# A change to a kernel

A Trainium2 kernel in raw Bass. Each change is traced through the code before it is run; then its result is given, and at the end why.

## The inputs

From the reference program:

~~~python
kernel_name = 'mk_gnn_preln_d4_gnn_r16_f4b2e1'
~~~

The reference program's inputs, by name, type and shape:

~~~text
x: float32 [6250, 128]
src: int32 [200000]
dst: int32 [200000]
edge_attr_16: float32 [200000, 16]
edge_type_8: int32 [200000]
L0_gnn_W_l: float32 [128, 128]
L0_gnn_b_l: float32 [128]
L0_gnn_W_r: float32 [128, 128]
L1_gnn_coeff: float32 [8, 2]
L1_gnn_W: float32 [3, 128, 128]
L1_gnn_h_bias: float32 [128]
L1_gnn_loop_weight: float32 [128, 128]
L2_gnn_Wq: float32 [128, 128]
L2_gnn_bq: float32 [128]
L2_gnn_Wk: float32 [128, 128]
L2_gnn_bk: float32 [128]
L2_gnn_Wv: float32 [128, 128]
L2_gnn_bv: float32 [128]
L2_gnn_We: float32 [16, 128]
L2_gnn_Wskip: float32 [128, 128]
L2_gnn_bskip: float32 [128]
L2_gnn_Wbeta: float32 [384, 1]
~~~

## The kernel

This version passes the check below. Parts that the changes do not touch are left out, as marked.

~~~python
import concourse.bass as bass
from concourse import mybir
from concourse.alu_op_type import AluOpType as ALU
from contextlib import ExitStack
F32 = mybir.dt.float32
I32 = mybir.dt.int32
U16 = mybir.dt.uint16
BF16 = mybir.dt.bfloat16
F16 = mybir.dt.float16
ACT = mybir.ActivationFunctionType
AX = mybir.AxisListType
ENGINE = mybir.EngineType
P = 128
N, D, E = 6250, 128, 200000
NB = -(-N // P)
# ... lines 16 to 18 left out
EP, EC = 125, 1600
NBIN = NB + 1
G = 8
TILES = -(-(E // P + NB) // (2 * G)) * 2 * G
GROUPS = TILES // G
ITERS = GROUPS // 2
WD = 4
WS = 3 + ED
QE = HEADS * ED
QW = D + QE + HEADS
SC = 16
CQ = EC // 4
LB = 7
GAP = 256
# ... lines 33 to 35 left out
        self.eng, self.sem, self.n = eng, sem, 0
# ... lines 37 to 40 left out
def wide(stat, rows=NB):
# ... lines 42 to 66 left out
def scatter_pool(nc, pool, table, rows, words, staged, sent):
    with pool.Fori(0, EC // (2 * SC)) as i:
        for s in range(2):
            pool.wait_ge(staged[s], i + 1)
            pool.nop(nofuse=True)
            for j in range(SC):
                pool.indirect_dma_start(table, bass.IndirectOffsetOnAxis(ap=rows[:, s, j:j + 1], axis=0),
                                        words[:, s, j, :], None).then_inc(sent[s], 16)
    for s in range(2):
        pool.wait_ge(sent[s], 16 * EC // 2)
def blocks_of(nc, engine, table, first, count):
    _, values = nc.values_load_multi_w_load_instructions(
        table[0:1, bass.ds(first, count)], engines=(engine,), min_val=0, max_val=NB - 1,
        skip_runtime_bounds_check_because="the sort writes block numbers below NB")
    return values
def build(nc, x_in, src_in, dst_in, ea_in, et_in, wl_in, bl_in, wr_in, coeff_in, w1_in, hb_in, loop_in,
          wq_in, bq_in, wk_in, bk_in, wv_in, bv_in, we_in, wskip_in, bskip_in, wbeta_in, out):
    h_tab = nc.dram_tensor("h_tab", (NB * P, D), F32).ap()
    kv_tab = nc.dram_tensor("kv_tab", (NB * P, 2 * D), F32).ap()
    by_dst = nc.dram_tensor("by_dst", (TILES * P, WD), I32).ap()
    by_src = nc.dram_tensor("by_src", (TILES * P, WS), I32).ap()
    with ExitStack() as keep:
        def sb(name, shape, dt=F32, where=keep):
            return where.enter_context(nc.sbuf_tensor(name, list(shape), dt))
# ... lines 91 to 95 left out
        place = sb("place", [P, P])
        minus = sb("minus", [P, P])
        before = sb("before", [P, P], BF16)
# ... lines 99 to 102 left out
        with ExitStack() as edges:
# ... lines 104 to 109 left out
            with ExitStack() as sums0:
                acc = sb("acc0", [P, NB, D + 1], F32, sums0)
                sum_phase(nc, "l0", acc, D + 1, place, blk_dst, by_dst, WD, h_tab)
                mean_phase(nc, acc, x, h, tmp, stat, ident, eps, wl_in, bl_in, wr_in, h_tab, edge, ea_in, by_src)
        with ExitStack() as sums1:
            acc = sb("acc1", [P, NB, 2 * D], F32, sums1)
            acc3 = acc[:].rearrange("p b c -> p (b c)")[:, 0:NB * D].rearrange("p (b c) -> p b c", c=D)
            relation_phase(nc, acc, place, minus, before, blk_dst, blk_src, by_dst, by_src, h_tab, rep)
            with ExitStack() as heads:
                qtab = sb("qtab", [P, NB, QW], F32, heads)
                skip = tmp
                project_phase(nc, acc, x, h, tmp, stat, ident, eps, w1_in, hb_in, loop_in, wq_in, bq_in, wk_in,
                              bk_in, wv_in, bv_in, we_in, wskip_in, bskip_in, kv_tab, qtab, skip)
                att = acc[:].rearrange("p b c -> p (b c)")[:, 0:NB * (D + HEADS)].rearrange(
                    "p (b c) -> p b c", c=D + HEADS)
                attend_phase(nc, acc, att, qtab, h, rep, ident, place, blk_src, by_src, kv_tab)
# ... lines 126 to 128 left out
def sort_phase(nc, x_in, src_in, dst_in, et_in, coeff_in, x, h, tmp, stat, ident, place, minus, before,
               blk_dst, blk_src, eps, edge, h_tab, by_dst, by_src):
    dst_i, srcf, dstf, row_src = edge
    with ExitStack() as own:
        sb = lambda name, shape, dt=F32: own.enter_context(nc.sbuf_tensor(name, list(shape), dt))
        sem = lambda name: own.enter_context(nc.semaphore(name))
        src_i = sb("src_i", [EP, EC], I32)
        wordf = sb("wordf", [EP, EC, WD - 1])
        row_dst = sb("row_dst", [EP, EC], I32)
# ... lines 138 to 141 left out
        onehot = [sb(f"onehot{s}", [EP, EC], BF16) for s in range(2)]
        cnt = sb("cnt", [P, EC])
        run = sb("run", [P, EC])
        int_a = sb("int_a", [P, EC], I32)
        int_b = sb("int_b", [P, EC], I32)
# ... lines 147 to 154 left out
        tint = sb("tint", [P, 2], I32)
# ... lines 156 to 159 left out
        rows = sb("rows", [EP, 2, SC], I32)
        words = sb("words", [EP, 2, SC, WD], I32)
        banks = [own.enter_context(nc.psum_tensor(f"sort_ps{s}", [P, 4, 512], F32)) for s in range(2)]
        et_i = row_dst
        pos = run
        zero = h[:].rearrange("p b d -> p (b d)").bitcast(I32)
# ... lines 166 to 168 left out
        oh_ready = [sem(f"onehot_ready{s}") for s in range(2)]
# ... lines 170 to 178 left out
        with nc.Block() as block:
            @block.sync
            def _(sp):
# ... lines 182 to 193 left out
                for table, size in ((dst_flat, ZD), (src_flat, ZS)):
                    for at in range(0, size, NB * D):
                        n = min(NB * D, size - at)
                        sp.dma_start(table[:, at:at + n], zero[:, 0:n]).then_inc(zeroed, 16)
# ... lines 198 to 201 left out
            def _(pool):
# ... lines 203 to 208 left out
                for table, size, base in ((place, P, 1), (minus, P, -1), (bins, NBIN, 0), (tile_no, TILES, 0)):
                    ch.link(nc.gpsimd.iota(table[:], pattern=[[1 if base >= 0 else -1, size]], base=base, channel_multiplier=0,
# ... lines 211 to 214 left out
                for half in range(2):
                    keep_where(lower[:, 64 * half:64 * half + 64], ALU.is_gt, 0.0, 0, [[1, 64]], -1)
# ... lines 217 to 229 left out
                scatter_pool(nc, pool, by_dst, rows, words, staged, sent)
            @block.scalar
            def _(act):
                act.wait_ge(sorted_dst, 1)
                def copies(i, s, at):
                    nc.scalar.activation(rows[:, s, :], row_dst[:, bass.ds(at, SC)], ACT.Copy)
                    nc.scalar.activation(words[:, s, :, 0:1], src_i[:, bass.ds(at, SC)].unsqueeze(2), ACT.Copy)
                    return nc.scalar.activation(words[:].bitcast(F32)[:, s, :, 1:WD], wordf[:, bass.ds(at, SC), :], ACT.Copy)
# ... lines 238 to 240 left out
            def _(dve):
                ch = Chain(dve, steps)
                for s in range(2):
                    dve.nop(nofuse=True).then_inc(oh_used[s], 1)
                    dve.nop(nofuse=True).then_inc(slot_used[s], 1)
# ... lines 246 to 250 left out
                def sort(turn, key, place_out, sign, row_out, blk):
# ... lines 252 to 254 left out
                    ch.link(nc.vector.tensor_scalar(place_out, int_b[0:EP, :].unsqueeze(2), 1.0, sign, ALU.add, ALU.mult))
                    half = NBIN // 2
                    with dve.Fori(0, half) as i:
                        for s in range(2):
                            dve.wait_ge(oh_used[s], i + (turn * 2 * half + 1))
                            nc.vector.tensor_scalar(onehot[s][:], binf[:], bins[0:EP, bass.ds(2 * i + s, 1)], None,
                                                    ALU.is_equal).then_inc(oh_ready[s], 1)
# ... lines 262 to 264 left out
                    ch.link(nc.vector.tensor_tensor_scan(run[:], cnt[:], int_b[:].bitcast(F32), 0.0, ALU.add, ALU.add))
                    ch.link(nc.vector.tensor_tensor(cnt[:], run[:], cnt[:], ALU.subtract))
                    ch.link(nc.vector.tensor_scalar(tint[:, 0:1], run[:, EC - 1:EC], float(P - 1), None, ALU.add))
# ... lines 268 to 273 left out
                    ch.link(nc.vector.tensor_scalar(int_a[:], cnt[:], tcol[:, 2:3], None, ALU.add))
# ... lines 275 to 278 left out
                    nc.vector.tensor_copy(blk[:].rearrange("p (c q) -> p c q", c=4), banks[1][0:1, :, 0:TILES // 4]).then_inc(blk_used, 1)
                    with dve.Fori(0, half) as i:
                        for s in range(2):
                            dve.wait_ge(slot_used[s], i + (turn * half + 1))
                            nc.vector.tensor_scalar(sel[s][:], ones[:, 0:EP], hilo[:, bass.ds(2 * i + s, 1)], None, ALU.mult)
                            nc.vector.tensor_scalar(onehot[s][:], binf[:], bins[0:EP, bass.ds(2 * i + s, 1)], None,
                                                    ALU.is_equal).then_inc(oh_ready[s], 1)
                        for s in range(2):
                            dve.wait_ge(oh_used[s], i + (turn * 2 * half + half + 2))
                            if s:
                                dve.wait_ge(slot_used[0], i + (turn * half + 2))
                            else:
                                dve.wait_ge(slot_used[1], i + (turn * half + 1))
                            dve.nop(nofuse=True)
                            nc.vector.copy_predicated(pos[0:EP, :].rearrange("p (c q) -> p c q", c=4),
                                                      onehot[s][:].bitcast(U16).rearrange("p (c q) -> p c q", c=4),
                                                      banks[s][0:EP, :, 0:CQ]).then_inc(slot_used[s], 1)
                    dve.wait_ge(slot_used[1], (turn + 1) * half + 1)
# ... lines 297 to 304 left out
                int_p = cnt[:].bitcast(I32)
                dve.wait_ge(et_loaded, 32)
                for b in range(BASES):
                    for r in range(RELS):
# ... lines 309 to 312 left out
                        else:
                            ch.link(nc.vector.scalar_tensor_tensor(w, is_rel, coeff[0:EP, r, b:b + 1], w, ALU.mult, ALU.add))
# ... lines 315 to 319 left out
                nc.vector.memset(tcol[:, 0:1], 0.0).then_inc(h_ready, 1)
                sort(1, src_i, srcf[:].unsqueeze(2), -1.0, row_src, blk_src)
            @block.tensor
            def _(pe):
                pe.wait_ge(consts, 1)
                half = NBIN // 2
                for turn in range(2):
                    if turn:
                        pe.wait_ge(slot_used[1], turn * half + 1)
                        pe.wait_ge(slot_used[0], turn * half + 1)
                    for c in range(4):
                        nc.tensor.matmul(banks[0][:, c, 0:CQ], twice[:, 0:P], zeros16[:], start=True, stop=False)
                    with pe.Fori(0, half) as i:
                        for s in range(2):
                            pe.wait_ge(oh_ready[s], i + turn * 2 * half + 1)
                            pe.nop(nofuse=True)
                            for c in range(4):
                                last = nc.tensor.matmul(banks[0][:, c, 0:CQ], twice[0:EP, bass.ds((P - s) - i * 2, P)],
                                                        onehot[s][:, c * CQ:(c + 1) * CQ], start=False, stop=False)
                            last.then_inc(oh_used[s], 1)
                    for c in range(4):
                        last = nc.tensor.matmul(banks[0][:, c, 0:CQ], twice[:, 0:P], zeros16[:], start=False, stop=True)
                    last.then_inc(cnt_ready, 1)
                    pe.wait_ge(tiles_ready, turn + 1)
                    nc.tensor.matmul(banks[1][:, 0, 0:1], lower[:], tcol[:, 0:1], start=True, stop=True).then_inc(base_ready, 1)
                    pe.wait_ge(reached_ready, turn + 1)
                    for c in range(4):
                        last = nc.tensor.matmul(banks[1][0:1, c, 0:TILES // 4], real[:], reached[:, c * (TILES // 4):(c + 1) * (TILES // 4)],
                                                start=True, stop=True)
                    last.then_inc(blk_ready, 1)
                    pe.wait_ge(blk_used, turn + 1)
                    pe.nop(nofuse=True)
                    with pe.Fori(0, half) as i:
                        for s in range(2):
                            pe.wait_ge(oh_ready[s], i + turn * 2 * half + half + 1)
                            pe.wait_ge(slot_used[s], i + (turn * half + 1))
                            for c in range(4):
                                cut = slice(c * CQ, (c + 1) * CQ)
                                nc.tensor.matmul(banks[s][0:EP, c, 0:CQ], before[0:EP, 0:EP], onehot[s][:, cut], start=True, stop=False)
                                last = nc.tensor.matmul(banks[s][0:EP, c, 0:CQ], sel[s][:], start[:, cut], start=False, stop=True)
                            last.then_inc(oh_used[s], 1)
def load_group(sp, table, words, g, ready):
    rows = table.rearrange("(g r) w -> g (r w)", r=P * G)
    sp.dma_start(words[:].rearrange("p j w -> p (j w)"),
                 rows[bass.ds(g, 1), :].rearrange("a (p c) -> (a p) c", p=P)).then_inc(ready, 16)
def gather_group(pool, table, words, rows, width, ready):
    for j in range(G):
        pool.indirect_dma_start(rows[:, j, 0:width], None, table,
                                bass.IndirectOffsetOnAxis(ap=words[:, j, 0:1], axis=0)).then_inc(ready, 16)
def one_hot(nc, dve_out, place, places, tiles):
    return nc.vector.tensor_tensor(dve_out, place[:].unsqueeze(1).to_broadcast([P, tiles, P]),
                                   places.to_broadcast([P, tiles, P]), ALU.is_equal)
# ... lines 372 to 432 stand in the diff
    with ExitStack() as own:
        sb = lambda name, shape, dt=F32: own.enter_context(nc.sbuf_tensor(f"l0n_{name}", list(shape), dt))
        sem = lambda name: own.enter_context(nc.semaphore(f"l0n_{name}"))
        ps = lambda name: own.enter_context(nc.psum_tensor(f"l0n_{name}", [P, LB + 1, P], F32))
        w_raw = sb("w_raw", [P, 2, D])
        wT = sb("wT", [P, 2, D])
        bias = sb("bias", [P, D])
        a7, h7 = sb("a7", [P, LB, D]), sb("h7", [P, LB, D])
        aT, hT = sb("aT", [P, LB, P]), sb("hT", [P, LB, P])
        ps_a, ps_h, ps_o = ps("ps_a"), ps("ps_h"), ps("ps_o")
        rows = sb("rows", [EP, 2, SC], I32)
        attr = [sb(f"attr{s}", [EP, SC, ED]) for s in range(2)]
        words = sb("words", [EP, 2, SC, WS], I32)
        staged = [sem(f"staged{s}") for s in range(2)]
        sent = [sem(f"sent{s}") for s in range(2)]
        attr_ready = [sem(f"attr_ready{s}") for s in range(2)]
        w_loaded, wT_ready, wT_copied, steps = sem("w_loaded"), sem("wT_ready"), sem("wT_copied"), sem("steps")
        taken, turned, copied, product, summed = sem("taken"), sem("turned"), sem("copied"), sem("product"), sem("summed")
        var_ready, root_ready, h_ready, h_stored = sem("var"), sem("root"), sem("h_ready"), sem("h_stored")
        rounds = EC // (2 * SC)
        with nc.Block() as block:
            @block.sync
            def _(sp):
                sp.dma_start(w_raw[:, 0, :], wl_in).then_inc(w_loaded, 16)
                sp.dma_start(w_raw[:, 1, :], wr_in).then_inc(w_loaded, 16)
                sp.dma_start(bias[:], bl_in.unsqueeze(0).to_broadcast([P, D])).then_inc(w_loaded, 16)
                ea = ea_in.rearrange("(p c) w -> p (c w)", p=EP)
                for s in range(2):
                    sp.dma_start(attr[s][:].rearrange("p c w -> p (c w)"),
                                 ea[:, s * SC * ED:(s + 1) * SC * ED]).then_inc(attr_ready[s], 16)
                def attributes(i):
                    for s in range(2):
                        sp.wait_ge(staged[s], i)
                        sp.dma_start(attr[s][:].rearrange("p c w -> p (c w)"),
                                     ea[:, bass.ds(i * (2 * SC * ED) + s * SC * ED, SC * ED)]).then_inc(attr_ready[s], 16)
                with sp.Fori(1, rounds // 2) as i:
                    attributes(i)
                sp.wait_ge(h_ready, 1)
                sp.dma_start(h_tab.rearrange("(b p) d -> p b d", p=P), h[:]).then_inc(h_stored, 16)
                with sp.Fori(rounds // 2, rounds) as i:
                    attributes(i)
                sp.wait_ge(h_stored, 16)
            @block.gpsimd
            def _(pool):
                scatter_pool(nc, pool, by_src, rows, words, staged, sent)
            @block.scalar
            def _(act):
                wf = words[:].bitcast(F32)
                def copies(i, s, at):
                    act.wait_ge(attr_ready[s], i * 16 + 16)
                    nc.scalar.activation(rows[:, s, :], row_src[:, bass.ds(at, SC)], ACT.Copy)
                    nc.scalar.activation(words[:, s, :, 0:1], dst_i[:, bass.ds(at, SC)].unsqueeze(2), ACT.Copy)
                    nc.scalar.activation(wf[:, s, :, 1:2], dstf[:, bass.ds(at, SC)].unsqueeze(2), ACT.Copy)
                    nc.scalar.activation(wf[:, s, :, 2:3], srcf[:, bass.ds(at, SC)].unsqueeze(2), ACT.Copy)
# ... lines 487 to 491 left out
            def _(dve):
                ch = Chain(dve, steps)
                ch.link(nc.vector.tensor_scalar(stat[:, 0, :].unsqueeze(2), acc[:, :, D:D + 1], 1.0, None, ALU.max))
                ch.link(nc.vector.reciprocal(stat[:, 1, :], stat[:, 0, :]))
                dve.nop(nofuse=True).then_inc(turned, 1)
# ... lines 497 to 499 left out
                ch.link(nc.vector.tensor_tensor(x[:], x[:], bias[:].unsqueeze(1).to_broadcast([P, NB, D]), ALU.add))
                with dve.Fori(0, NB // LB) as i:
                    here = bass.ds(i * LB, LB)
                    dve.wait_ge(turned, i + 1)
                    nc.vector.tensor_tensor(a7[:], acc[:, here, 0:D], stat[:, 1, here].unsqueeze(2).to_broadcast([P, LB, D]), ALU.mult)
# ... lines 505 to 509 left out
                    nc.vector.tensor_tensor(x[:, here, :], x[:, here, :], ps_o[:, 0:LB, :], ALU.add).then_inc(summed, 1)
                dve.wait_ge(summed, NB // LB)
# ... lines 512 to 514 left out
            def _(pe):
# ... lines 516 to 520 left out
                pe.nop(nofuse=True)
                with pe.Fori(0, NB // LB) as i:
# ... lines 523 to 532 left out
def relation_phase(nc, acc, place, minus, before, blk_dst, blk_src, by_dst, by_src, h_tab, rep):
    T2, H = 2 * G, G // 2
    with ExitStack() as own:
        sb = lambda name, shape, dt=F32: own.enter_context(nc.sbuf_tensor(f"l1_{name}", list(shape), dt))
        sem = lambda name: own.enter_context(nc.semaphore(f"l1_{name}"))
        ps = lambda name, shape: own.enter_context(nc.psum_tensor(f"l1_{name}", shape, F32))
        words_d = [sb(f"words_d{s}", [P, G, WD], I32) for s in range(2)]
        words_s = [sb(f"words_s{s}", [P, G, WS], I32) for s in range(2)]
        rows = [sb(f"rows{s}", [P, G, D]) for s in range(2)]
        msg = [sb(f"msg{s}", [P, G, 2 * D]) for s in range(2)]
        onehot = [sb(f"onehot{s}", [P, G, P]) for s in range(2)]
        apart = [sb(f"apart{q}", [P, H, P]) for q in range(2)]
# ... lines 545 to 549 left out
        sums = ps("sums", [P, G, GAP])
# ... lines 551 to 555 left out
        rows_ready = [sem(f"rows_ready{b}") for b in range(4)]
        scaled, summed, added, kept = sem("scaled"), sem("summed"), sem("added"), sem("kept")
        oh_ready, ohs_ready, ranked, firsts, picked, absent_ready = (
            sem("onehot_ready"), sem("onehot_s_ready"), sem("ranked"), sem("firsts"), sem("picked"), sem("absent_ready"))
        with nc.Block() as block:
            @block.sync
            def _(sp):
                table = by_dst.rearrange("(g r) w -> g (r w)", r=P * G)
                with sp.Fori(0, ITERS) as i:
                    for s in range(2):
                        for q in range(2):
                            sp.wait_ge(oh_ready, i * 4 + (2 * s + q + 1))
                            sp.nop(nofuse=True)
                            sp.wait_ge(scaled, i * T2 + (s * G + (q + 1) * H))
                            sp.dma_start(words_d[s][:, q * H:(q + 1) * H, :].rearrange("p j w -> p (j w)"),
                                         table[bass.ds(i * 2 + s, 1), :].rearrange("a (p c) -> (a p) c", p=P)[:, q * H * WD:(q + 1) * H * WD]
                                         ).then_inc(dready[2 * s + q], 16)
                        sp.wait_ge(picked, i * 2 + (s + 1))
                        load_group(sp, by_src, words_s[s], 2 * i + s, sready[s])
            @block.gpsimd
            def _(pool):
                with pool.Fori(0, ITERS) as i:
                    for b in range(4):
                        s, q = b // 2, b % 2
                        pool.wait_ge(dready[b], i * 16 + 16)
                        pool.wait_ge(scaled, i * T2 + (b + 1) * H)
                        pool.nop(nofuse=True)
                        for j in range(q * H, (q + 1) * H):
                            pool.indirect_dma_start(rows[s][:, j, :], None, h_tab,
                                                    bass.IndirectOffsetOnAxis(ap=words_d[s][:, j, 0:1], axis=0)).then_inc(rows_ready[b], 16)
            @block.scalar
            def _(act):
                def by_destination(i, s, q):
                    h = s % 2
                    act.wait_ge(dready[2 * h + q], i * 16 + (16 + 16 * (s // 2)))
                    act.wait_ge(oh_ready, i * 4 + (2 * s + q + 3))
                    for j in range(H):
                        last = nc.scalar.activation(apart[q][:, j, :], minus[:], ACT.Abs,
                                                    bias=words_d[h][:].bitcast(F32)[:, q * H + j, 1:2])
                    last.then_inc(apart_ready, 1)
                    act.wait_ge(apart_ready, i * 4 + (2 * s + q + 1))
                    act.wait_ge(summed, i * T2 + (s * G + (q + 1) * H))
                    nc.scalar.activation(onehot[h][:, q * H:(q + 1) * H, :], apart[q][:], ACT.Relu,
                                         bias=place[:, 0:1], scale=-1.0).then_inc(oh_ready, 1)
                def step(i, s, last=False):
                    for j in range(G):
                        if j % H == 0:
                            act.wait_ge(rows_ready[2 * s + j // H], i * (16 * H) + 16 * H)
                        if j % 2 == 0:
                            act.wait_ge(summed, i * T2 + (s * G + j + 2))
                        for b in range(BASES):
                            done = nc.scalar.activation(msg[s][:, j, b * D:(b + 1) * D], rows[s][:, j, :], ACT.Copy,
                                                        scale=words_d[s][:].bitcast(F32)[:, j, 2 + b:3 + b])
                        done.then_inc(scaled, 1)
                        if j % H == H - 1 and not last:
                            by_destination(i, s + 1, j // H)
                act.nop(nofuse=True).then_inc(oh_ready, 4)
                for q in range(2):
                    by_destination(0, 0, q)
                with act.Fori(0, ITERS - 1) as i:
                    for s in range(2):
                        step(i, s)
                step(ITERS - 1, 0)
                step(ITERS - 1, 1, last=True)
            @block.vector
            def _(dve):
                def by_source(i, s, q):
                    h, cut = s % 2, slice(q * H, (q + 1) * H)
                    if q == 0:
                        dve.wait_ge(sready[h], i * 16 + (16 + 16 * (s // 2)))
                    one_hot(nc, onehot_s[h][:, cut], minus, words_s[h][:].bitcast(F32)[:, cut, 2:3], H).then_inc(ohs_ready, 1)
# ... lines 627 to 630 left out
                def first_edges(i, s, q):
                    cut = slice(q * H, (q + 1) * H)
# ... lines 633 to 635 left out
                def step(i, s, last=False):
                    blocks_d = blocks_of(nc, ENGINE.DVE, blk_dst, i * T2 + s * G, G)
                    blocks_s = blocks_of(nc, ENGINE.DVE, blk_src, i * T2 + s * G, G)
                    dve.wait_ge(picked, i * 2 + (s + 3))
                    dve.wait_ge(kept, i * T2 + (s * G + T2))
                    nc.vector.tensor_scalar(absent[:], pick[s][:, :, 1:2], 0.0, None, ALU.is_equal).then_inc(absent_ready, 1)
                    for j in range(G):
                        t = i * T2 + (s * G + j)
                        if j % 2 == 0:
                            dve.wait_ge(summed, t + (2 + T2))
                        dve.wait_ge(added, t + T2)
                        a = acc[:, bass.ds(blocks_d[j], 1), :]
                        nc.vector.tensor_tensor(a, a, sums[:, j:j + 1, :], ALU.add).then_inc(added, 1)
                        if j == 0:
                            dve.wait_ge(absent_ready, i * 2 + (s + 1))
                        dve.wait_ge(kept, t + T2)
                        r = rep[:, bass.ds(blocks_s[j], 1), :]
                        nc.vector.scalar_tensor_tensor(r, r, absent[:, j, :], pick[s][:, j:j + 1, 0:WS - 1], ALU.mult, ALU.add).then_inc(kept, 1)
                        if j == 0:
                            dve.wait_ge(firsts, i * 4 + (2 * s + 2))
                        if last:
                            continue
                        if j < 2:
                            by_source(i, s + 1, j)
                        if j in (2, 3):
                            split_words(i, s + 1, j - 2)
                        elif j in (4, 5):
                            first_edges(i, s + 1, j - 4)
                nc.vector.memset(rep[:], 0.0).then_inc(kept, T2)
                nc.vector.memset(acc[:], 0.0).then_inc(added, T2)
                dve.nop(nofuse=True).then_inc(scaled, T2)
                dve.nop(nofuse=True).then_inc(summed, T2)
                dve.nop(nofuse=True).then_inc(picked, 2)
                dve.nop(nofuse=True).then_inc(split, 1)
# ... lines 670 to 672 left out
                with dve.Fori(0, ITERS - 1) as i:
                    for s in range(2):
                        step(i, s)
                step(ITERS - 1, 0)
                step(ITERS - 1, 1, last=True)
            @block.tensor
            def _(pe):
                def ranks(i, s):
                    for j in range(G):
                        if j % H == 0:
                            pe.wait_ge(ohs_ready, i * 4 + (2 * s + j // H + 1))
# ... lines 684 to 686 left out
                        if j % H == H - 1:
                            last.then_inc(ranked, 1)
                def picks(i, s):
                    for j in range(G):
                        if j % H == 0:
                            pe.wait_ge(firsts, i * 4 + (2 * s + j // H + 1))
                        if j == 0:
                            pe.wait_ge(split, i * 4 + (2 * s + 3))
                            pe.wait_ge(kept, i * T2 + (s * G + G))
# ... lines 696 to 699 left out
                def step(i, s, last=False):
                    for j in range(G):
                        if j == H and not last:
                            ranks(i, s + 1)
                        if j % H == 0:
                            pe.wait_ge(oh_ready, i * 4 + (2 * s + j // H + 5))
                        if j % 2 == 0:
                            pe.wait_ge(added, i * T2 + (s * G + j + 2 + G))
                        pe.wait_ge(scaled, i * T2 + (s * G + j + 1 + T2))
                        nc.tensor.matmul(sums[:, j, :], onehot[s][:, j, :], msg[s][:, j, :], start=True, stop=True).then_inc(summed, 1)
                    if not last:
                        picks(i, s + 1)
# ... lines 712 to 718 left out
def project_phase(nc, acc, x, h, tmp, stat, ident, eps, w1_in, hb_in, loop_in, wq_in, bq_in, wk_in, bk_in,
                  wv_in, bv_in, we_in, wskip_in, bskip_in, kv_tab, qtab, skip):
    QS = D + QE + D
    with ExitStack() as own:
        sb = lambda name, shape, dt=F32: own.enter_context(nc.sbuf_tensor(f"l2p_{name}", list(shape), dt))
        sem = lambda name: own.enter_context(nc.semaphore(f"l2p_{name}"))
# ... lines 725 to 739 left out
        steps, taken, turned, copied, product, summed = (sem(n) for n in ("steps", "taken", "turned", "copied", "product", "summed"))
# ... lines 741 to 744 left out
        R = NB // LB
        def first_half():
            with ExitStack() as mem:
                ps_i = [mem.enter_context(nc.psum_tensor(f"l2p_ps_i{k}", [P, LB + 1, P], F32)) for k in range(3)]
                ps_o = mem.enter_context(nc.psum_tensor("l2p_ps_o", [P, LB + 1, P], F32))
                with nc.Block() as block:
# ... lines 751 to 769 left out
                    def _(act):
                        with act.Fori(0, R) as i:
# ... lines 772 to 775 left out
                            nc.scalar.activation(in7[:, 2], acc[:, here, D:2 * D], ACT.Copy).then_inc(taken, 1)
                        norm_scalar(nc, act, stat, eps, var_ready, root_ready)
                    @block.vector
                    def _(dve):
                        ch = Chain(dve, steps)
                        dve.nop(nofuse=True).then_inc(turned, 1)
# ... lines 782 to 795 left out
                        with dve.Fori(0, R) as i:
# ... lines 797 to 802 left out
                            nc.vector.tensor_tensor(x[:, here, :], x[:, here, :], ps_o[:, 0:LB, :], ALU.add).then_inc(summed, 1)
                        dve.wait_ge(summed, R)
# ... lines 805 to 826 left out
        def second_half():
            with ExitStack() as mem:
# ... lines 829 to 831 left out
                with nc.Block() as block:
                    @block.sync
                    def _(sp):
                        rows = kv_tab.rearrange("(r b p) c -> r p b c", b=LB, p=P)
                        with sp.Fori(0, R) as i:
                            sp.wait_ge(kv_read, i * LB + (LB + 1))
                            sp.dma_start(rows[bass.ds(i, 1)].rearrange("a p b c -> (a p) b c"), acc[:, bass.ds(i * LB, LB), :]).then_inc(kv_stored, 16)
                        sp.wait_ge(kv_stored, 16 * R)
                    @block.scalar
                    def _(act):
                        for n in (turned2, kv_ready, kv_read):
                            act.nop(nofuse=True).then_inc(n, 1)
                        with act.Fori(0, R) as i:
                            act.wait_ge(turned2, i + 1)
                            nc.scalar.activation(h7[:], h[:, bass.ds(i * LB, LB), :], ACT.Copy).then_inc(taken2, 1)
# ... lines 847 to 850 left out
                    def _(dve):
                        with dve.Fori(0, R) as i:
                            for j in range(LB):
# ... lines 854 to 857 left out
                                nc.vector.tensor_tensor(skip[:, b, :], qs[:, :, D + QE:QS], bqs[:, D + QE:QS].unsqueeze(1), ALU.add).then_inc(qs_read, 1)
                                dve.wait_ge(kv_ready, i * LB + (j + 2))
                                nc.vector.tensor_tensor(acc[:, b, :], ps_kv[j % 3][:, 0:2 * D].unsqueeze(1), bkv[:].unsqueeze(1), ALU.add).then_inc(kv_read, 1)
# ... lines 861 to 877 left out
def attend_phase(nc, whole, acc, qtab, h, rep, ident, place, blk, by_src, kv_tab):
    T2, Q = 2 * G, G // 2
    SCALE = HC ** -0.5
    C = D + HEADS
    with ExitStack() as own:
        sb = lambda name, shape, dt=F32: own.enter_context(nc.sbuf_tensor(f"l2_{name}", list(shape), dt))
        sem = lambda name: own.enter_context(nc.semaphore(f"l2_{name}"))
        ps = lambda name, shape: own.enter_context(nc.psum_tensor(f"l2_{name}", shape, F32))
        words = [sb(f"words{s}", [P, G, WS], I32) for s in range(2)]
        kv = [sb(f"kv{s}", [P, G, 2 * D]) for s in range(2)]
        room, used = h[:].rearrange("p b d -> p (b d)"), [0]
        def carve(tiles, size):
            at = used[0]
            used[0] += tiles * size
            return room[:, at:at + tiles * size].rearrange("p (t c) -> p t c", t=tiles)
        onehot = [carve(G, P) for s in range(2)]
# ... lines 894 to 905 left out
        words_ready = [sem(f"words_ready{b}") for b in range(4)]
        kv_ready = [sem(f"kv_ready{b}") for b in range(4)]
        names = ("onehot_ready", "flipped", "flip_copied", "queried", "multiplied", "scored", "exped", "msg_ready", "summed", "added", "steps", "apart_ready")
        oh_ready, flipped, flip_copied, queried, multiplied, scored, exped, msg_ready, summed, added, steps, apart_ready = (sem(n) for n in names)
        HALVES = 2 * GROUPS
        def half(m):
# ... lines 912 to 922 left out
        with nc.Block() as block:
            @block.sync
            def _(sp):
                rows = by_src.rearrange("(g r) w -> g (r w)", r=P * G)
                def load(i, b):
                    s, q = half(b)
                    sp.dma_start(words[s][:, q * Q:(q + 1) * Q, :].rearrange("p j w -> p (j w)"),
                                 rows[bass.ds(i * 2 + s, 1), :].rearrange("a (p c) -> (a p) c", p=P)[:, q * Q * WS:(q + 1) * Q * WS]
                                 ).then_inc(words_ready[b], 16)
# ... lines 932 to 938 left out
            def _(pool):
# ... lines 940 to 949 left out
                for b in range(4):
                    pool.wait_ge(words_ready[b], 16)
                    pool.nop(nofuse=True)
                    gather(b)
                with pool.Fori(1, ITERS) as i:
                    for b in range(4):
                        pool.wait_ge(words_ready[b], i * 16 + 16)
# ... lines 957 to 960 left out
            def _(act):
# ... lines 962 to 964 left out
                def one_hots(i, n):
                    s, q = half(n)
                    cut = slice(q * Q, (q + 1) * Q)
                    act.wait_ge(words_ready[n % 4], (i + n // 4) * 16 + 16)
                    if not (isinstance(i, int) and 4 * i + n < 2):
                        act.wait_ge(oh_ready, 4 * i + (n - 1))
                    for e in range(Q):
                        last = nc.scalar.activation(apart[q][:, e, :], place[:], ACT.Abs, bias=words[s][:].bitcast(F32)[:, q * Q + e, 2:3])
                    last.then_inc(apart_ready, 1)
                    act.wait_ge(apart_ready, 4 * i + (n + 1))
                    nc.scalar.activation(onehot[s][:, cut, :], apart[q], ACT.Relu, bias=one[:, 0:1], scale=-1.0).then_inc(oh_ready, 1)
                def step(i, n):
                    if not last_of(i, n, 1):
                        flip_copy(i, n + 1)
                    q = n % 2
                    act.wait_ge(scored, 4 * i + (n + 1))
                    nc.scalar.activation(msg[q][:, :, D:C], score[q][:, 1], ACT.Exp, scale=SCALE).then_inc(exped, 1)
                    if not last_of(i, n, 2):
                        one_hots(i, n + 2)
# ... lines 984 to 989 left out
            def _(dve):
# ... lines 991 to 994 left out
                for k in range(HEADS):
                    last = nc.vector.tensor_tensor(by_head[:, :, k, :], qtab[:, :, D + k * ED:D + (k + 1) * ED], rep[:, :, 2:WS - 1], ALU.mult)
# ... lines 997 to 1001 left out
                nc.vector.tensor_tensor(qtab[:, :, D + QE:QW], part[:, 0], part[:, 1], ALU.add).then_inc(guard_ready, 1)
                nc.vector.memset(acc, 0.0).then_inc(added, G)
                def add(i, n, e, blocks):
                    if e % 2 == 0:
                        dve.wait_ge(summed, i * T2 + (n * Q + e + 2))
                    dve.wait_ge(added, i * T2 + (n * Q + e + G))
                    a = acc[:, bass.ds(blocks[e], 1), :]
                    nc.vector.tensor_tensor(a, a, ps_s[:, e:e + 1, 0:C], ALU.add).then_inc(added, 1)
                def step(i, n):
                    s, q = half(n)
                    cut = slice(q * Q, (q + 1) * Q)
                    first = isinstance(i, int) and 4 * i + n == 0
                    heads = lambda ap, c: ap.rearrange("p t (n c) -> p t n c", n=HEADS)
                    blocks = None if first else blocks_of(nc, ENGINE.DVE, blk, i * T2 + (n - 1) * Q, Q)
                    def add_before(e):
                        if not first:
                            add(i, n - 1, e, blocks)
                    sc = score[q]
                    dve.wait_ge(queried, 4 * i + (n + 1))
                    dve.wait_ge(kv_ready[n % 4], (i + n // 4) * (16 * Q) + 16 * Q)
                    nc.vector.tensor_tensor(prod[:, :, :, 0:HC], heads(ps_q[q][:, :, 0:D], HC), heads(kv[s][:, cut, 0:D], HC), ALU.mult)
                    add_before(0)
                    nc.vector.tensor_tensor(prod[:, :, :, HC:HC + ED], heads(ps_q[q][:, :, D:D + QE], ED),
                                            words[s][:].bitcast(F32)[:, cut, 3:WS].unsqueeze(2).to_broadcast([P, Q, HEADS, ED]),
                                            ALU.mult).then_inc(multiplied, 1)
                    add_before(1)
                    dve.wait_ge(multiplied, 4 * i + (n + 1))
                    nc.vector.tensor_reduce(sc[:, 0], prod, AX.X, ALU.add).then_inc(steps, 1)
                    add_before(2)
                    dve.wait_ge(steps, 4 * i + (n + 1))
                    nc.vector.tensor_tensor(sc[:, 1], sc[:, 0], ps_q[q][:, :, D + QE:QW], ALU.subtract).then_inc(scored, 1)
                    add_before(3)
                    dve.wait_ge(exped, 4 * i + (n + 1))
                    nc.vector.tensor_tensor(heads(msg[q][:, :, 0:D], HC), heads(kv[s][:, cut, D:2 * D], HC),
                                            msg[q][:, :, D:C].unsqueeze(3).to_broadcast([P, Q, HEADS, HC]),
                                            ALU.mult).then_inc(msg_ready, 1)
                steps_of(dve, step)
                blocks = blocks_of(nc, ENGINE.DVE, blk, TILES - Q, Q)
# ... lines 1040 to 1042 left out
            def _(pe):
                def flip(i, n):
                    s, q = half(n)
                    pe.wait_ge(oh_ready, 4 * i + (n + 1))
# ... lines 1047 to 1049 left out
                def sum_up(i, n):
                    s, q = half(n)
                    pe.wait_ge(msg_ready, 4 * i + (n + 1))
                    for e in range(Q):
                        nc.tensor.matmul(ps_s[:, e, 0:C], onehot[s][:, q * Q + e, :], msg[q][:, e, :], start=True, stop=True).then_inc(summed, 1)
                def step(i, n):
                    q = n % 2
                    blocks = blocks_of(nc, ENGINE.PE, blk, i * T2 + n * Q, Q)
                    pe.wait_ge(flip_copied, 4 * i + (n + 1))
                    for e in range(Q):
                        last = nc.tensor.matmul(ps_q[q][:, e, 0:QW], turned[q][:, e, :],
                                                qtab[:, bass.ds(blocks[e], 1), :].rearrange("p a c -> p (a c)"), start=True, stop=True)
                    last.then_inc(queried, 1)
                    if not (isinstance(i, int) and 4 * i + n == 0):
                        sum_up(i, n - 1)
                    if not last_of(i, n, 1):
                        flip(i, n + 1)
# ... lines 1067 to 1070 left out
def beta_phase(nc, acc, skip, x, h, tmp, stat, eps, wbeta_in, h_tab):
    with ExitStack() as own:
        sb = lambda name, shape, dt=F32: own.enter_context(nc.sbuf_tensor(f"l2b_{name}", list(shape), dt))
        sem = lambda name: own.enter_context(nc.semaphore(f"l2b_{name}"))
# ... lines 1075 to 1081 left out
        with nc.Block() as block:
# ... lines 1083 to 1095 left out
            def _(dve):
# ... lines 1097 to 1099 left out
                for k in range(HEADS):
                    part = slice(k * HC, (k + 1) * HC)
                    last = nc.vector.tensor_tensor(att[:, :, part], acc[:, :, part], rden[:, :, k:k + 1].to_broadcast([P, NB, HC]), ALU.mult)
# ... lines 1103 to 1109 left out
                nc.vector.tensor_tensor(z[:, 0, :], z[:, 2, :], z[:, 3, :], ALU.add).then_inc(z_ready, 1)
# ... lines 1111 to 1119 left out
def final_phase(nc, acc, x, out):
    with nc.semaphore("last_sum") as done, nc.semaphore("out_stored") as stored:
        with nc.Block() as block:
            @block.vector
            def _(dve):
                nc.vector.tensor_tensor(x[:], x[:], acc, ALU.add).then_inc(done, 1)
# ... lines 1126 to 1149 left out
~~~

## The check

Each version is built for the chip and then run in the instruction-level simulator with its race detector on. The run must end, and the outputs must be finite and agree with the reference within bounds. A version can fail by a data race, a semaphore race, a deadlock, NaN or inf, wrong values, a read of memory that it has not written, or a refusal by the build. The simulator fills memory that was never written with NaN and refuses most reads of bytes that still belong to an earlier tile. The race detector takes semaphore waits and drains, with what follows from them, as order. Queue order serves between TensorE's matmuls and transposes, except in the row-tile case below; on another engine it does not order a compute instruction's write after an earlier compute instruction's read, whatever the distance. It also counts as data races, when nothing orders them, two engines on one PSUM bank and 32-partition quadrant, reads included; two matmuls from different row tiles of one tiling mode into one bank and quadrant; and two Pool instructions in which different Q7 cores both read or both write the same 16 partitions, the cores being counted from each operand's start partition. A wait on an engine's compute instruction covers its earlier compute instructions. Most reads of SBUF or PSUM bytes last written under another tensor's name are refused, padding included.

## Change 1, to the kernel above

~~~diff
--- before.py
+++ after.py
@@ -372,61 +372,79 @@
 def upper(words):
     return words.bitcast(BF16).rearrange("... (c two) -> ... c two", two=2)[..., 1]
 def sum_phase(nc, tag, acc, cols, place, blk, sorted_edges, width, table):
-    T2 = 2 * G
+    H, RING, AHEAD = G // 2, 4, 2
+    T4 = RING * H
     with ExitStack() as own:
         sb = lambda name, shape, dt=F32: own.enter_context(nc.sbuf_tensor(f"{tag}_{name}", list(shape), dt))
         sem = lambda name: own.enter_context(nc.semaphore(f"{tag}_{name}"))
-        words = [sb(f"words{s}", [P, G, width], I32) for s in range(2)]
-        rows = [sb(f"rows{s}", [P, G, cols]) for s in range(2)]
-        onehot = [sb(f"onehot{s}", [P, G, P]) for s in range(2)]
-        sums = [own.enter_context(nc.psum_tensor(f"{tag}_sums{s}", [P, G, GAP], F32)) for s in range(2)]
-        words_ready = [sem(f"words_ready{s}") for s in range(2)]
-        rows_ready = [sem(f"rows_ready{s}") for s in range(2)]
+        words = [sb(f"words{b}", [P, H, width], I32) for b in range(RING)]
+        rows = [sb(f"rows{b}", [P, H, cols]) for b in range(RING)]
+        onehot = [sb(f"onehot{b}", [P, H, P]) for b in range(RING)]
+        sums = [own.enter_context(nc.psum_tensor(f"{tag}_sums{b}", [P, H, GAP], F32)) for b in range(RING)]
+        words_ready = [sem(f"words_ready{b}") for b in range(RING)]
+        rows_ready = [sem(f"rows_ready{b}") for b in range(RING)]
         oh_ready, summed, added = sem("onehot_ready"), sem("summed"), sem("added")
         at = 1 if width == WD else 2
         with nc.Block() as block:
             @block.sync
             def _(sp):
+                quads = sorted_edges.rearrange("(g r) w -> g (r w)", r=P * G)
                 with sp.Fori(0, ITERS) as i:
-                    for s in range(2):
-                        sp.wait_ge(summed, i * T2 + (s * G + G))
-                        load_group(sp, sorted_edges, words[s], 2 * i + s, words_ready[s])
+                    for b in range(RING):
+                        sp.wait_ge(summed, i * T4 + (b + 1) * H)
+                        half = slice((b % 2) * H * width, (b % 2 + 1) * H * width)
+                        sp.dma_start(words[b][:].rearrange("p j w -> p (j w)"),
+                                     quads[bass.ds(i * 2 + b // 2, 1), :].rearrange("a (p c) -> (a p) c", p=P)[:, half]
+                                     ).then_inc(words_ready[b], 16)
             @block.gpsimd
             def _(pool):
                 with pool.Fori(0, ITERS) as i:
-                    for s in range(2):
-                        pool.wait_ge(words_ready[s], i * 16 + 16)
-                        pool.wait_ge(summed, i * T2 + (s * G + G))
+                    for b in range(RING):
+                        pool.wait_ge(words_ready[b], i * 16 + 16)
+                        pool.wait_ge(summed, i * T4 + (b + 1) * H)
                         pool.nop(nofuse=True)
-                        gather_group(pool, table, words[s], rows[s], D, rows_ready[s])
+                        for j in range(H):
+                            pool.indirect_dma_start(rows[b][:, j, 0:D], None, table,
+                                                    bass.IndirectOffsetOnAxis(ap=words[b][:, j, 0:1], axis=0)
+                                                    ).then_inc(rows_ready[b], 16)
             @block.vector
             def _(dve):
+                def one_hots(i, b):
+                    s = b % RING
+                    dve.wait_ge(words_ready[s], i * 16 + (16 + 16 * (b // RING)))
+                    one_hot(nc, onehot[s][:], place, words[s][:].bitcast(F32)[:, :, at:at + 1], H).then_inc(oh_ready, 1)
+                def step(i, b, last=False):
+                    if not (last and b + AHEAD >= RING):
+                        one_hots(i, b + AHEAD)
+                    blocks = blocks_of(nc, ENGINE.DVE, blk, i * T4 + b * H, H)
+                    for j in range(H):
+                        if j % 2 == 0:
+                            dve.wait_ge(summed, i * T4 + (b * H + j + 2 + T4))
+                        dve.wait_ge(added, i * T4 + (b * H + j + T4))
+                        a = acc[:, bass.ds(blocks[j], 1), :]
+                        nc.vector.tensor_tensor(a, a, sums[b][:, j:j + 1, 0:cols], ALU.add).then_inc(added, 1)
                 if cols > D:
-                    for s in range(2):
-                        nc.vector.memset(rows[s][:, :, D:cols], 1.0)
-                nc.vector.memset(acc[:], 0.0).then_inc(added, T2)
-                dve.nop(nofuse=True).then_inc(summed, T2)
-                with dve.Fori(0, ITERS) as i:
-                    for s in range(2):
-                        dve.wait_ge(words_ready[s], i * 16 + 16)
-                        one_hot(nc, onehot[s][:], place, words[s][:].bitcast(F32)[:, :, at:at + 1], G).then_inc(oh_ready, 1)
-                        blocks = blocks_of(nc, ENGINE.DVE, blk, i * T2 + s * G, G)
-                        for j in range(G):
-                            if j % 2 == 0:
-                                dve.wait_ge(summed, i * T2 + (s * G + j + 2 + T2))
-                            dve.wait_ge(added, i * T2 + (s * G + j + T2))
-                            a = acc[:, bass.ds(blocks[j], 1), :]
-                            nc.vector.tensor_tensor(a, a, sums[s][:, j:j + 1, 0:cols], ALU.add).then_inc(added, 1)
+                    for b in range(RING):
+                        nc.vector.memset(rows[b][:, :, D:cols], 1.0)
+                nc.vector.memset(acc[:], 0.0).then_inc(added, T4)
+                dve.nop(nofuse=True).then_inc(summed, T4)
+                for b in range(AHEAD):
+                    one_hots(0, b)
+                with dve.Fori(0, ITERS - 1) as i:
+                    for b in range(RING):
+                        step(i, b)
+                for b in range(RING):
+                    step(ITERS - 1, b, last=True)
             @block.tensor
             def _(pe):
                 with pe.Fori(0, ITERS) as i:
-                    for s in range(2):
-                        pe.wait_ge(oh_ready, i * 2 + (s + 1))
-                        pe.wait_ge(rows_ready[s], i * (16 * G) + 16 * G)
-                        for j in range(G):
+                    for b in range(RING):
+                        pe.wait_ge(oh_ready, i * RING + (b + 1))
+                        pe.wait_ge(rows_ready[b], i * (16 * H) + 16 * H)
+                        for j in range(H):
                             if j % 2 == 0:
-                                pe.wait_ge(added, i * T2 + (s * G + j + 2))
-                            nc.tensor.matmul(sums[s][:, j, 0:cols], onehot[s][:, j, :], rows[s][:, j, :],
+                                pe.wait_ge(added, i * T4 + (b * H + j + 2))
+                            nc.tensor.matmul(sums[b][:, j, 0:cols], onehot[b][:, j, :], rows[b][:, j, :],
                                              start=True, stop=True).then_inc(summed, 1)
 def mean_phase(nc, acc, x, h, tmp, stat, ident, eps, wl_in, bl_in, wr_in, h_tab, edge, ea_in, by_src):
     dst_i, srcf, dstf, row_src = edge
~~~

### Trace

1. The hunk, piece by piece.
- Constants: `T2 = 2 * G` = 16 becomes H = 4, RING = 4, AHEAD = 2, `T4 = RING * H` = 16.
- Buffers: words, rows, onehot and the PSUM `sums` go from two of G = 8 tiles to four of H = 4. `words_ready` and `rows_ready` become four each.
- SP: four half-group loads per trip, waiting on `summed`, sliced by `half`.
- Pool: four sets of H gathers, `rows_ready[b]` +64 per trip.
- DVE: four memsets of the ones column, `one_hots` two quads early, a loop of ITERS - 1 trips, a peeled tail.
- PE: four quads per trip, waits on `oh_ready`, `rows_ready[b]`, `added`.

2. Sizes. E // P = 1562, plus NB = 49 is 1611, so TILES = 1616, GROUPS = 202, ITERS = 101. A quad is numbered m = 4i + b, 0 to 403; 404 · 4 = 1616 tiles. Each `sums[b]` is 4 · 256 · 4 = 4096 B, two banks; four use 16384 B, the whole PSUM, exactly what two of 8192 B used. Rows, one-hots and words hold the same payload bytes as before. Four more semaphores than the old seven make 11. Space closes.

3. Does each quad hold the edges whose blocks are looked up? Old layout: group g, partition p holds its rows 8p to 8p+7, and j is the tile. The new source is group `i * 2 + b // 2`, columns from `(b % 2) * H * width`. For l0 with b = 3, i = 0: group 1, words 16 to 31, which are tiles 4 to 7 of that group, hence global tiles 12 to 15. `blocks_of(..., i * T4 + b * H, H)` starts at 12. For i = 100, b = 3: group 201, tiles 1612 to 1615, inside TILES. For l0 (width WD), shapes are [128, 16] on both sides of the DMA, with unit steps along each row. The indexing agrees.

4. May SP overwrite `words[b]` too early? It waits `summed >= i * T4 + (b + 1) * H` = 4(m+1). `summed` starts with 16 from `dve.nop(nofuse=True).then_inc(summed, T4)`, so the wait means at least 4(m-3) matmuls, quads 0 to m-4 complete. For m = 0 to 3 the thresholds 4, 8, 12, 16 are met by the initial credit. For m = 4 (i=1, b=0) it is 20: matmuls of quad 0 are done. Those waited on `oh_ready >= 1`, so the one-hot had read `words[0]`, and on `rows_ready[0] >= 64`, so the gathers had used their offsets. Early one-hots do not change this: they read words sooner than before, never later. Ordered.

5. Gathers into `rows[b]`. Pool waits `words_ready[b]` at 16(i+1) and the same `summed` threshold, hence after the matmuls of quad m-4 that read `rows[b]`. Four increments of 16 give 64 per trip, and PE waits `i * (16 * H) + 16 * H`: 64, then 128, last 6464. Two DMAs sharing one semaphore are a danger only when a partial count can serve; the Trainium skill's DMA page says only the full count proves landing. Here PE demands all four full counts, and the next four start only after that quad's matmuls. The same reasoning keeps `words_ready[b]` unambiguous: load m+4 follows matmul m, which follows both waiters of load m.

6. Ones column. `rows[b][:, :, D:cols]` is set for all four b, under the same tensor name, and the gather writes only 0:D. PE reads it after `oh_ready >= 1`, an increment on a later DVE instruction, which covers the memsets. The nop may release SP and Pool before the memsets finish; the bytes they write are disjoint. First reads are covered.

7. Is `onehot[s]` rewritten while PE still reads it? Step m writes the one-hot of quad m+2 into slot (m+2) % 4, last used by quad m-2. Step m-2 on DVE waited at j = 2 for `summed >= 4(m-2) + 4 + 16`, all four matmuls of that quad. Sample: i=0, b=2 calls `one_hots(0, 4)`, s = 0, waiting `words_ready[0] >= 32`; step 0 had already waited `summed >= 20`, all of quad 0. For m = 0 and 1, slots 2 and 3 are fresh. The write also follows the older DVE write of that slot through PE. An AHEAD of 2 in a ring of 4 leaves room.

8. Count of one-hots: two in the prologue, 400 in the 100 loop trips (up to `one_hots(99, 5)`, quad 401), then tail b = 0 and 1 give quads 402 and 403; b = 2, 3 skip. Total 404. PE's last wait is `100 * 4 + 4` = 404. The largest words wait is for quads 400 to 403: 16 · 101 = 1616, matching SP's 101 loads per slot. Not short, not over.

9. PSUM. Tiles j = 0, 1 share one bank and 2, 3 the next. DVE on even j waits `summed >= t + 2 + 16`, so both matmuls of that bank are done before it is read. PE on even j waits `added >= t + 2`; `added` begins at 16, so both adds for tiles t-16 and t-15, the last users of that bank, are complete. For t = 16: needs 18, adds 0 and 1. While DVE reads `sums[b]`, PE may write other slots, which are other banks. Each matmul is its own group with start=True, so clearing the partner's bits loses nothing.

10. The accumulator. Two tiles can carry the same block, so each add must follow the one before. `dve.wait_ge(added, i * T4 + (b * H + j + T4))` is t + 16, the memset credit plus all t earlier adds. At t = 0 it is 16, the memset of `acc`. The interleaved one-hot touches neither `acc` nor `sums`. This also covers the VectorE page's warning that the DRAIN after every DVE op does not protect a read after write.

11. Can the earlier `words_ready` wait form a cycle? Step m on DVE blocks for words of quad m+2. SP issues that after matmuls of quad m-2. PE for quad m-2 needs its one-hot (issued at step m-4), its rows, and adds of quad m-6, all behind DVE already. Rows for m-2 need words m-2 and matmuls m-6. For m = 0, words 2 need only the credit. After that DVE waits for matmuls of quad m, whose one-hot was issued two steps earlier and whose adds needed are of quad m-4. No cycle.

12. Could a wait on `summed`, `added` or `oh_ready` be met by differing increments? PE cannot increment `summed` before the nop's credit, since its first matmul needs `oh_ready`, posted after that nop. Afterward `summed` rises from PE alone, `added` and `oh_ready` from DVE alone, each in its engine's order. PE running behind the one-hot counter only sees a higher value from later instructions of the same engine.

13. Legality. The new one-hot takes [P, 4, P] SBUF operands starting at partition 0; the add reads one PSUM tensor input. `blocks_of` gets constant starts in the tail, as `TILES - Q` is constant in the attend phase, and loads four values instead of eight. The last threshold on DVE is 100 · 16 + 12 + 4 + 16 = 1632 for `summed`, equal to 16 + 1616. The tail terminates.

14. Weighing. No fault was found in order, counts, indexing, banks or space. The riskiest new access is the early write of `onehot[(b + 2) % 4]` against the matmuls of two quads back; it is closed by DVE's own `dve.wait_ge(summed, i * T4 + (b * H + j + 2 + T4))` at j = 2 of step m-2. The forecast is that the version passes.

Verdict before the run: it passes the check (chance of passing: 93 in 100).

### Result

The version passed the check. It also gave the right result on a Trainium2 chip.

## Why change 1 passed

A near version failed with a data race:

~~~text
PsumBankConflict: PSUM bank conflict (core 0): DVE READ(l0_sums0) and the earlier PE WRITE(l0_sums0) both use PSUM bank 0, partitions 0-31, and nothing orders them: the earlier instruction is PE instruction #1228 and engine DVE is only synchronized with PE instructions through #1227.
Prior Instruction I-1424 :  PE Matmult wait:S[l0_added]>=R[PE_tmp_1421] out=[dt.float32@l0_sums0_set+256:[[1024, 128], [1, 129]]] in=[dt.float32@l0_rows0_set+129:[[516, 128], [1, 129]], dt.float32@l0_onehot0_set+128:[[512, 128], [1, 128]]] start_tensor_calc=True stop_tensor_calc=True tile_size=(128, 128) tile_position=(0, 0)  update:S[l0_summed]++1
[cut]
~~~

From that version to this one:

~~~diff
--- before.py
+++ after.py
@@ -419,5 +419,6 @@
                     blocks = blocks_of(nc, ENGINE.DVE, blk, i * T4 + b * H, H)
                     for j in range(H):
-                        dve.wait_ge(summed, i * T4 + (b * H + j + 1 + T4))
+                        if j % 2 == 0:
+                            dve.wait_ge(summed, i * T4 + (b * H + j + 2 + T4))
                         dve.wait_ge(added, i * T4 + (b * H + j + T4))
                         a = acc[:, bass.ds(blocks[j], 1), :]
@@ -442,5 +443,6 @@
                         pe.wait_ge(rows_ready[b], i * (16 * H) + 16 * H)
                         for j in range(H):
-                            pe.wait_ge(added, i * T4 + (b * H + j + 1))
+                            if j % 2 == 0:
+                                pe.wait_ge(added, i * T4 + (b * H + j + 2))
                             nc.tensor.matmul(sums[b][:, j, 0:cols], onehot[b][:, j, :], rows[b][:, j, :],
                                              start=True, stop=True).then_inc(summed, 1)
~~~

The easiest place to break is a PSUM bank shared by two tiles. `GAP` is 256 fp32, so tiles j and j + 1 of `sums[b]` (j even) fill one 2 KiB bank. The PSUM page says TensorE writing while VectorE reads the same bank and quadrant collides, even at different columns.

In this version both sides wait by pairs. On even j, DVE waits `summed` at `i * T4 + (b * H + j + 2 + T4)`, so both matmuls of the bank are done before its first add. On even j, PE waits `added` at `i * T4 + (b * H + j + 2)`, so both adds of the slot's last use are done before the bank is written again.

The near version waited one tile at a time: `j + 1 + T4` on DVE and `j + 1` on PE. At t = 0 DVE needed only `summed` 17, the matmul of j = 0, while PE could write j = 1. The message shows this: the matmul output is `l0_sums0_set+256`, the j = 1 tile, in bank 0, and DVE is synchronized only through #1227 while the write is #1228. The DVE read is likely the j = 0 add; its operand is not printed. The reverse overlap, PE writing j = 0 while DVE reads j = 1 of the old quad, is not allowed by `j + 1` on PE alone: PE also waits `oh_ready` for the new quad's one-hot, which DVE issues after all the adds of the old quad, and a wait on a compute instruction covers the earlier compute instructions of its engine. The fault is therefore removed by the DVE wait; the paired `added` wait on PE repeats an order that already holds (inferred from the code, not run separately).

The trace in hindsight. Step 9 decided it: it put tiles 0 and 1 in one bank and checked the waits of both engines by pairs, which is the line the near version lacks. Recounted: 18 for `added` at t = 16, 20 for `summed` in step 7, 404 one-hots, 6464 on `rows_ready`, 1616 on `words_ready` and 1632 as the last `summed` wait all hold. The pass confirms the early one-hot (step 7), the absence of a cycle (step 11) and the termination of the peeled tail (steps 8 and 13) in the simulator. The separate chip result was right as well. No step rested on left-out lines.

To carry over. When a PSUM ring is recut into smaller slots, check which tiles still share a 2 KiB bank, and that both the reader's and the writer's waits cover every tile of that bank, not only the tile being touched.
